# A change to a kernel

A Trainium2 kernel in raw Bass. Each change is traced through the code before it is run; then its result is given, and at the end why.

## The inputs

From the reference program:

~~~python
kernel_name = 'mk_adj_resnorm_d4_adj_r2_8dc669'
~~~

The reference program's inputs, by name, type and shape:

~~~text
x: float32 [32, 256, 256]
adj: float32 [32, 256, 256]
nodemask: bool [32, 256]
L0_gnn_W: float32 [256, 512]
L1_gnn_W1: float32 [256, 256]
L1_gnn_b1: float32 [256]
L1_gnn_W2: float32 [256, 256]
L1_gnn_b2: float32 [256]
L1_gnn_W3: float32 [256, 256]
L1_gnn_b3: float32 [256]
L2_gnn_W_qkv: float32 [256, 1536]
L2_gnn_W_out: float32 [512, 256]
L2_gnn_b_out: float32 [256]
L3_gnn_W_qk: float32 [128, 256]
L3_gnn_W_v: float32 [256, 256]
~~~

## The kernel

This version passes the check below. Parts that the changes do not touch are left out, as marked.

~~~python
from contextlib import ExitStack
import numpy as np
import concourse.bass as bass
from concourse import mybir
F32 = mybir.dt.float32
F32R = mybir.dt.float32r
ALU = mybir.AluOpType
ACT = mybir.ActivationFunctionType
AX = mybir.AxisListType
def graph_blocks_kernel(nc, x_d, adj_d, nodemask, xT_d, adjT_d, w0_d, w123_d, L1_b1, L1_b2, L1_b3, wqkv_d, wout_d,
                        L2_bout, w3_d, out):
    G, N, F = out.shape
# ... lines 13 to 29 left out
    with ctx:
# ... lines 31 to 34 left out
        def sems(name, n=2):
            return [sem(f"{name}_{i}") for i in range(n)]
# ... lines 37 to 73 left out
        x1_pre = sb("x1_pre", [P, NT, F])
        x1 = sb("x1", [P, NT, F])
# ... lines 76 to 78 left out
        x2_pre = sb("x2_pre", [P, NT, F])
        x2 = sb("x2", [P, NT, F])
# ... lines 81 to 92 left out
        x3_pre = sb("x3_pre", [P, NT, F])
        x3 = sb("x3", [P, NT, F])
# ... lines 95 to 106 left out
        x4_pre = sb("x4_pre", [P, NT, F])
        y_sb = sb("y_sb", [P, 2, NT, F])
        wout_raw = y_sb.rearrange("p b t f -> p (b t) f")
# ... lines 110 to 114 left out
        def hid_of(g):
            return x3_pre if g == 1 else hid
# ... lines 117 to 119 left out
        mv = sb("mv", [P, 4, NT, 2])
# ... lines 121 to 148 left out
            return ap.rearrange("p (a b) -> p a b", a=2)
        dma_w0, dma_w123 = sems("dma_w0"), sems("dma_w123", 3)
        (dma_mask, dma_w3, dma_wqkv, dma_wout, dma_biases) = (
            sem(n) for n in ("dma_mask", "dma_w3", "dma_wqkv", "dma_wout", "dma_biases"))
        dma_x, dma_adj, dma_mask_row, dma_out = (sems(n) for n in ("dma_x", "dma_adj", "dma_mask_row", "dma_out"))
        dma_xT, dma_adjT = sems("dma_xT"), sems("dma_adjT")
        pool_const, pool_ident = sem("pool_const"), sem("pool_ident")
        pool_var, pool_rstd = sems("pool_var", 4), sems("pool_rstd", 4)
        pool_minus, pool_centre = sems("pool_minus"), sems("pool_centre")
        act_x3, act_y = sem("act_x3"), sem("act_y")
        (pe_mask, pe_w0, pe_w3, pe_xT, pe_adjT, pe_sup0, pe_self, pe_agg, pe_gcn, pe_x2T, pe_v,
         pe_qk, pe_scores, pe_probT, pe_pv, pe_y, pe_x3T, pe_proj3, pe_adjk, pe_gate_row, pe_gate_col) = (
            sem(n) for n in ("pe_mask", "pe_w0", "pe_w3", "pe_xT", "pe_adjT", "pe_sup0", "pe_self", "pe_agg",
                             "pe_gcn", "pe_x2T", "pe_v", "pe_qk", "pe_scores", "pe_probT", "pe_pv",
                             "pe_y", "pe_x3T", "pe_proj3", "pe_adjk", "pe_gate_row", "pe_gate_col"))
        pe_sup, pe_hid = sems("pe_sup", 3), sems("pe_hid")
        (act_w, act_mask, act_mask_fp, act_xT, act_adjT, act_deg, act_exp_adj, act_minus_big, act_sup0, act_self,
         act_x1_hi, act_x2T, act_v, act_qk, act_exp, act_probT, act_oT, act_x3T, act_qkv3, act_gate_exp,
         act_gate_col) = (
            sem(n) for n in ("act_w", "act_mask", "act_mask_fp", "act_xT", "act_adjT", "act_deg", "act_exp_adj",
                             "act_minus_big", "act_sup0", "act_self", "act_x1_hi", "act_x2T", "act_v", "act_qk",
                             "act_exp", "act_probT", "act_oT", "act_x3T", "act_qkv3", "act_gate_exp",
                             "act_gate_col"))
        act_sup, act_hid, act_hid_hi = sems("act_sup", 3), sems("act_hid"), sems("act_hid_hi")
# ... lines 173 to 185 stand in the diff
        def nth(g, p):
            return min(PAIRS * g + p + 1, PAIRS * G)
        def nth2(g, p, i):
            return min(2 * (PAIRS * g + p) + i + 1, 2 * PAIRS * G)
        def live(g):
# ... lines 191 to 202 stand in the diff
            def fetch(dst, src, g, semaphore):
                sp.dma_start(dst[:, g % 2], src[bass.ds(g, 1)].rearrange("g p n f -> (g p) n f")) \
                    .then_inc(semaphore[g % 2], 16)
            def load_x(g):
                fetch(xT_sb, xT_d, g, dma_xT)
            def load_adjT(g):
                fetch(adjT_sb, adjT_d, g, dma_adjT)
            def load_adj(g):
                fetch(adj_sb, adj_d, g, dma_adj)
            def load_nodes(g):
                fetch(x_sb, x_d, g, dma_x)
                sp.dma_start(mask_row[:, g % 2], nodemask[bass.ds(g, 1)].broadcast_to([P, N])) \
                    .then_inc(dma_mask_row[g % 2], 16)
            def load_rest(g):
                load_adjT(g)
                load_adj(g)
                load_nodes(g)
            def load(g):
                reuse(sp, dve_x1_pre, once(g - 2))
                reuse(sp, dve_adjT, once(g - 2))
                reuse(sp, dve_xT, once(g - 2))
                reuse(sp, dve_adj_sum, once(g - 2))
                reuse(sp, act_deg, once(g - 2))
                reuse(sp, dve_extra, once(g - 2))
                reuse(sp, act_minus_big, once(g - 2))
                load_x(g)
# ... lines 229 to 235 stand in the diff
            load_x(0)
            def load_w0(half):
                sp.dma_start(w0_raw[:, :, (1 - half) * F:(2 - half) * F], w0_d[half]).then_inc(dma_w0[half], 16)
            def load_w123(i):
                sp.dma_start(w123_raw[:, i], w123_d[i]).then_inc(dma_w123[i], 16)
            load_w0(0)
            load_w0(1)
            load_adjT(0)
            load_x(1)
            load_adj(0)
            load_w123(0)
            load_nodes(0)
            load_adjT(1)
            load_w123(1)
            load_w123(2)
            sp.dma_start(b1_col[:, :], L1_b1.rearrange("(k p) -> p k", p=P), allow_slow_non_contiguous=True) \
                .then_inc(dma_biases, 16)
            sp.dma_start(b2_col[:, :], L1_b2.rearrange("(k p) -> p k", p=P), allow_slow_non_contiguous=True) \
                .then_inc(dma_biases, 16)
            sp.dma_start(b3_row[:, :], L1_b3.rearrange("(a f) -> a f", a=1).broadcast_to([P, F])) \
                .then_inc(dma_biases, 16)
            sp.dma_start(bout_row[:, :], L2_bout.rearrange("(a f) -> a f", a=1).broadcast_to([P, F])) \
                .then_inc(dma_biases, 16)
            load_adj(1)
            load_nodes(1)
            sp.dma_start(wqkv_raw[:, :, :], wqkv_d).then_inc(dma_wqkv, 16)
            sp.dma_start(wout_raw[:, :, :], wout_d).then_inc(dma_wout, 16)
            sp.dma_start(w3_raw[:, :, :], w3_d).then_inc(dma_w3, 16)
            for k in range(2, G + 6):
                if live(k):
                    load(k)
                if live(k - 6):
                    store(k - 6)
            for b in range(2):
                sp.wait_ge(dma_out[b], 16 * (G // 2))
        @block.gpsimd
        def _(pool):
            nc.gpsimd.memset(one[:, :], 1.0)
            nc.gpsimd.memset(eps[:, :], LN_EPS)
            nc.gpsimd.memset(minus_half[:, :], -0.5).then_inc(pool_const, 1)
            nc.gpsimd.memset(ident[:, :], 0.0).then_inc(pool_ident, 1)
            pool.wait_ge(pool_ident, 1)
            nc.gpsimd.affine_select(out=ident[:, :], in_=ident[:, :], compare_op=ALU.not_equal, fill=1.0,
                                    base=0, pattern=[[-1, P]], channel_multiplier=1).then_inc(pool_ident, 1)
            pool.wait_ge(pool_const, 1)
            def norm_rstd(k, g):
                if not live(g):
                    return
                pool.wait_ge(dve_mv[k], once(g))
                nc.gpsimd.tensor_tensor(mv[:, k, :, 1], mv[:, k, :, 1], eps[:, :], ALU.add) \
                    .then_inc(pool_var[k], 1)
                pool.wait_ge(pool_var[k], once(g))
                nc.gpsimd.tensor_tensor(rstd[:, k], mv[:, k, :, 1], minus_half[:, :], ALU.pow) \
                    .then_inc(pool_rstd[k], 1)
                if k >= 2:
                    nc.gpsimd.tensor_scalar(minus_mean[:, k - 2], mv[:, k, :, 0], -1.0, None, ALU.mult) \
                        .then_inc(pool_minus[k - 2], 1)
                    pool.wait_ge(pool_minus[k - 2], once(g))
                    pool.wait_ge(pool_rstd[k], once(g))
                    nc.gpsimd.tensor_tensor(centre[:, k - 2], minus_mean[:, k - 2], rstd[:, k], ALU.mult) \
                        .then_inc(pool_centre[k - 2], 1)
            def slot(s):
                norm_rstd(3, s - 4)
                norm_rstd(1, s)
                norm_rstd(2, s - 2)
                norm_rstd(0, s + 1)
            def first_graphs():
                norm_rstd(0, 0)
                norm_rstd(0, 1)
                norm_rstd(1, 0)
                norm_rstd(0, 2)
                norm_rstd(1, 1)
                norm_rstd(1, 2)
                norm_rstd(2, 0)
                norm_rstd(0, 3)
                norm_rstd(2, 1)
                norm_rstd(1, 3)
                norm_rstd(0, 4)
                norm_rstd(3, 0)
                norm_rstd(1, 4)
                norm_rstd(2, 2)
                norm_rstd(0, 5)
# ... lines 318 to 327 left out
        def _(act):
            def copy(dst, src, scale=1.0):
                return nc.scalar.activation(dst, src, ACT.Copy, scale=scale)
            def weight_hi(dst, src):
                return copy(dst, src).then_inc(act_w, 1)
# ... lines 333 to 366 left out
            def degrees(g):
# ... lines 368 to 370 left out
                reuse(act, dve_rdeg, once(g - 1))
# ... lines 372 to 375 left out
            def adj_exp(g):
# ... lines 377 to 379 left out
                reuse(act, dve_extra, once(g - 1))
# ... lines 381 to 392 left out
            def sup0_hi(g):
# ... lines 394 to 399 left out
                else:
                    reuse(act, pe_gcn, once(g - 1))
                    act.wait_ge(pe_sup0, once(g))
                copy(sup_of(g)[0][:, :, :], halves(bank(SUP0))).then_inc(act_sup0, 1)
            def self_copy(g):
# ... lines 405 to 407 left out
                reuse(act, dve_agg, once(g - 1))
                copy(self_part[:, :, :], halves(bank(SELF))).then_inc(act_self, 1)
            def x1_hi(g):
                if not live(g):
                    return
                act.wait_ge(dve_x[0], once(g))
                copy(fT_of(g)[0][:, :, :], x1[:, :, :]).then_inc(act_x1_hi, 1)
# ... lines 415 to 466 left out
                if not live(g):
                    return
                act.wait_ge(pe_pv, nth(g, p))
                copy(oT[0][:, p], bank(PV[p])[:, 0:N]).then_inc(act_oT, 1)
            def x3_hi(g):
                if not live(g):
                    return
                act.wait_ge(pe_x3T, once(g))
                copy(x3T[0][:, :, :], halves(bank(X3T))).then_inc(act_x3T, 1)
            def tail_qkv(g):
                if not live(g):
                    return
                act.wait_ge(pe_proj3, once(g))
                copy(qkv3[:, :, :], bank2(PROJ3)[:, :, 0:L3C]).then_inc(act_qkv3, 1)
            def gate_exps(g):
                if not live(g):
                    return
                act.wait_ge(dve_gate_shift, once(g))
                nc.scalar.activation(gate_exp[:, :], bank(GATE_ROW)[0:1, 0:N], ACT.Exp, bias=gate_shift[:, :],
                                     scale=-1.0, accum_out=gate_sum[:, :]).then_inc(act_gate_exp, 1)
            def gate_column(g):
                if not live(g):
                    return
# ... lines 490 to 496 stand in the diff
                    reuse(act, dve_x4_pre, once(g - 1))
                if k == 3:
                    reuse(act, dma_out[g % 2], 16 * (g // 2))
                src, dst = ((x3_pre, x3), (x4_pre, y_sb[:, g % 2]))[k - 2]
                for t in range(NT):
                    last = nc.scalar.activation(dst[:, t], src[:, t], ACT.Identity,
                                                bias=centre[:, k - 2, t:t + 1], scale=rstd[:, k, t:t + 1])
                last.then_inc(act_y if k == 3 else act_x3, 1)
            def slot(s):
                probs_t(s - 3, 2, 0)
                probs_t(s - 3, 2, 1)
                hidden(0, s - 1)
                hidden_hi(0, s - 1)
                probs_t(s - 3, 3, 0)
                probs_t(s - 3, 3, 1)
                out_hi(s - 3, 2)
                x_hi(s)
                degrees(s)
                exps(s - 2, 0, 0)
                out_hi(s - 3, 3)
                gate_exps(s - 4)
                sup_hi(1, s - 1)
                exps(s - 2, 0, 1)
                qk_hi(s - 2, 2)
                exps(s - 2, 1, 0)
                hidden(1, s - 1)
                hidden_hi(1, s - 1)
                adj_exp(s)
                exps(s - 2, 1, 1)
                mask_bias(s - 1)
                adj_hi(s)
                norm_apply(3, s - 5)
                sup_hi(2, s - 1)
                sup0_hi(s)
                values(s - 2)
                self_copy(s)
                qk_hi(s - 2, 3)
                gate_column(s - 4)
                probs_t(s - 2, 0, 0)
                probs_t(s - 2, 0, 1)
                probs_t(s - 2, 1, 0)
                probs_t(s - 2, 1, 1)
                x2_hi(s - 1)
                norm_apply(2, s - 3)
# ... lines 541 to 548 stand in the diff
                sup_hi(0, s)
                tail_qkv(s - 3)
                out_hi(s - 2, 1)
                qk_hi(s - 1, 1)
            def first_graphs():
                x_hi(0)
                w0_hi(0)
                w0_hi(1)
                adj_hi(0)
                sup0_hi(0)
                x_hi(1)
                degrees(0)
                self_copy(0)
                mask_bias(0)
                adj_exp(0)
                adj_hi(1)
                w123_hi(0)
                w123_hi(1)
                sup0_hi(1)
                self_copy(1)
                x1_hi(0)
                degrees(1)
                w123_hi(2)
                adj_exp(1)
# ... lines 573 to 656 left out
                norm_apply(2, 0)
                x3_hi(0)
# ... lines 659 to 673 left out
                x_hi(4)
                hidden_hi(0, 3)
                out_hi(1, 2)
                out_hi(1, 3)
                adj_hi(4)
                gate_exps(0)
                sup_hi(1, 3)
                exps(2, 0, 0)
                exps(2, 0, 1)
                exps(2, 1, 0)
                exps(2, 1, 1)
                qk_hi(2, 2)
                hidden(1, 3)
                hidden_hi(1, 3)
                self_copy(4)
                adj_exp(4)
                sup_hi(2, 3)
                mask_bias(3)
                sup0_hi(4)
                values(2)
                qk_hi(2, 3)
                gate_column(0)
                probs_t(2, 0, 0)
                probs_t(2, 0, 1)
# ... lines 698 to 706 stand in the diff
                out_hi(2, 1)
                exps(2, 3, 0)
                qk_hi(3, 0)
                exps(2, 3, 1)
                sup_hi(0, 4)
                tail_qkv(1)
                qk_hi(3, 1)
            def last_graphs():
                probs_t(G - 2, 2, 0)
                probs_t(G - 2, 2, 1)
                probs_t(G - 2, 3, 0)
                probs_t(G - 2, 3, 1)
                qk_hi(G - 1, 2)
                norm_apply(3, G - 4)
                exps(G - 1, 0, 0)
                out_hi(G - 2, 2)
                exps(G - 1, 0, 1)
                out_hi(G - 2, 3)
                exps(G - 1, 1, 0)
                exps(G - 1, 1, 1)
                gate_exps(G - 3)
                qk_hi(G - 1, 3)
                probs_t(G - 1, 0, 0)
                gate_column(G - 3)
                probs_t(G - 1, 0, 1)
                probs_t(G - 1, 1, 0)
# ... lines 733 to 745 stand in the diff
                probs_t(G - 1, 2, 1)
                probs_t(G - 1, 3, 0)
                probs_t(G - 1, 3, 1)
                out_hi(G - 1, 2)
# ... lines 750 to 762 stand in the diff
                slot(s)
            last_graphs()
        @block.vector
        def _(dve):
            V_ = nc.vector
            def f32(ap):
                return ap.bitcast(F32)
            def lo(dst, src, hi_part):
                return V_.tensor_tensor(dst, src, f32(hi_part), ALU.subtract)
            def weight_lo(dst, src, hi_part, number, last=True):
                dve.wait_ge(act_w, number)
                step = lo(dst, src, hi_part)
                if last:
                    step.then_inc(dve_w, 1)
            def wqkv_lo(k):
                for i in range(3):
                    weight_lo(wqkv[1][:, k, i].rearrange("p (h d) -> p h d", d=D),
                              wqkv_raw[:, k].rearrange("p (h i d) -> p i h d", i=3, d=D)[:, i],
                              wqkv[0][:, k, i].rearrange("p (h d) -> p h d", d=D), W_QKV + k, last=i == 2)
            def w0_lo(half):
                cols = slice((1 - half) * F, (2 - half) * F)
                weight_lo(w0[1][:, :, cols], w0_raw[:, :, cols], w0[0][:, :, cols], W0 + half)
            def w123_lo(i):
                weight_lo(w123[1][:, i], w123_raw[:, i], w123[0][:, i], W1 + i)
# ... lines 787 to 790 left out
            def norm_sums(k, src):
                for t in range(NT):
                    last = V_.bn_stats(out=bn[:, k, t], in_=src[:, t])
                last.then_inc(dve_bn[k], 1)
            def norm_stats(k, g):
                if not live(g):
                    return
                if k == 0:
                    dve.wait_ge(dve_x1_pre, once(g))
                if k == 1:
                    dve.wait_ge(dve_x2_pre, once(g))
                if k == 2:
                    dve.wait_ge(dve_x3_pre, once(g))
                if k == 3:
                    dve.wait_ge(dve_x4_pre, once(g))
                norm_sums(k, (x1_pre, x2_pre, x3_pre, x4_pre)[k])
            def norm_mean(k, g):
                if not live(g):
                    return
                dve.wait_ge(dve_bn[k], once(g))
                for t in range(NT):
                    last = V_.bn_aggr(out=mv[:, k, t], in_=bn[:, k, t])
                last.then_inc(dve_mv[k], 1)
            def norm_apply(k, g):
# ... lines 815 to 825 stand in the diff
                dve.wait_ge(act_xT, once(g))
                lo(fT_of(g)[1][:, :, :], xT_sb[:, g % 2], fT_of(g)[0][:, :, :]).then_inc(dve_xT, 1)
            def adj_lo(g):
                if not live(g):
                    return
                dve.wait_ge(act_adjT, once(g))
                lo(adjT[1][:, g % ADJS], adjT_sb[:, g % 2], adjT[0][:, g % ADJS]).then_inc(dve_adjT, 1)
            def degrees(g):
                if not live(g):
                    return
                dve.wait_ge(act_deg, once(g))
                V_.tensor_scalar(rdeg[:, :], deg[:, :], DEG_EPS, None, ALU.max).then_inc(dve_deg, 1)
                dve.wait_ge(dve_deg, once(g))
                V_.reciprocal(rdeg[:, :], rdeg[:, :]).then_inc(dve_rdeg, 1)
            def adj_sum(g):
                if not live(g):
                    return
                dve.wait_ge(act_exp_adj, once(g))
                V_.tensor_tensor(exp_adj[:, :, :], exp_adj[:, :, :], adj_sb[:, g % 2], ALU.add) \
                    .then_inc(dve_adj_sum, 1)
            def adj_extra(g):
                if not live(g):
                    return
# ... lines 849 to 851 left out
                reuse(dve, dve_prob, nth2(g - 2, 3, 1))
# ... lines 853 to 863 left out
            def aggregate(g):
# ... lines 865 to 869 left out
                for t in range(NT):
                    last = V_.scalar_tensor_tensor(out=x1_pre[:, t], in0=bank(AGG)[:, t * F:(t + 1) * F],
# ... lines 872 to 874 left out
            def relu_residual(g):
# ... lines 876 to 879 left out
                V_.scalar_tensor_tensor(out=x1_pre[:, :, :], in0=x1_pre[:, :, :], scalar=0.0, in1=x_sb[:, g % 2],
                                        op0=ALU.max, op1=ALU.add).then_inc(dve_x1_pre, 1)
            def bias_sum(dst, src, row):
                return V_.tensor_tensor(dst, src, row[:, :].unsqueeze(1).broadcast_to([P, NT, F]), ALU.add)
            def x1_bias(g):
# ... lines 885 to 888 left out
                bias_sum(x1_b3[:, :, :], x1[:, :, :], b3_row).then_inc(dve_x1_b3, 1)
            def x2_bias(g):
                if not live(g):
                    return
                bias_sum(x2_bout[:, g % 2], x2[:, :, :], bout_row).then_inc(dve_x2_bout, 1)
            def x1_lo(g):
# ... lines 895 to 897 left out
                lo(fT_of(g)[1][:, :, :], x1[:, :, :], fT_of(g)[0][:, :, :]).then_inc(dve_x1_lo, 1)
            def sup_lo(layer, g):
# ... lines 900 to 902 left out
                lo(sup_of(g)[1][:, :, :], halves(bank(SUP[layer])), sup_of(g)[0][:, :, :]).then_inc(dve_sup[layer], 1)
            def hidden_lo(layer, g):
# ... lines 905 to 907 left out
                lo(hidT_of(g)[1][:, :, :], hid_of(g)[:, :, :], hidT_of(g)[0][:, :, :]).then_inc(dve_hid[layer], 1)
            def gcn_out(g):
# ... lines 910 to 912 left out
                V_.tensor_tensor(x2_pre[:, :, :], halves(bank(GCN)), x1_b3[:, :, :], ALU.add) \
                    .then_inc(dve_x2_pre, 1)
            def x2_lo(g):
                if not live(g):
                    return
                dve.wait_ge(act_x2T, once(g))
                lo(x2T[1][:, :, :], halves(bank(X2T)), x2T[0][:, :, :]).then_inc(dve_x2T, 1)
# ... lines 920 to 934 left out
                last.then_inc(dve_scores, 1)
            def recip_sums(g, p):
                if not live(g):
                    return
                dve.wait_ge(act_exp, nth2(g, p, 1))
                dve.wait_ge(act_exp, nth2(g, p, 0))
                V_.reciprocal(rsum[:, p % 2], psum_exp[:, p % 2]).then_inc(dve_rsum, 1)
            def probs(g, p, h):
                if not live(g):
                    return
                if h == 0:
                    dve.wait_ge(dve_rsum, nth(g, p))
                for i in range(NT):
                    last = V_.scalar_tensor_tensor(out=prob[:, p % 2, i, h], in0=prob[:, p % 2, i, h],
                                                   scalar=rsum[:, p % 2, h, i:i + 1], in1=extra[:, g % 2, i],
                                                   op0=ALU.mult, op1=ALU.add)
                last.then_inc(dve_prob, 1)
            def out_lo(g, p):
                if not live(g):
                    return
                dve.wait_ge(act_oT, nth(g, p))
                lo(oT[1][:, p], bank(PV[p])[:, 0:N], oT[0][:, p]).then_inc(dve_oT, 1)
            def attention_out(g):
# ... lines 958 to 964 stand in the diff
            def x3_lo(g):
                if not live(g):
                    return
                dve.wait_ge(act_x3T, once(g))
                lo(x3T[1][:, :, :], halves(bank(X3T)), x3T[0][:, :, :]).then_inc(dve_x3T, 1)
            def tail_k(g):
                if not live(g):
                    return
                dve.wait_ge(act_qkv3, once(g))
                V_.tensor_copy(k3[:, :, 0], qkv3[:, :, D:2 * D]).then_inc(dve_k3_hi, 1)
                dve.wait_ge(dve_k3_hi, once(g))
                lo(k3[:, :, 1], qkv3[:, :, D:2 * D], k3[:, :, 0]).then_inc(dve_k3, 1)
            def tail_gate(g):
                if not live(g):
                    return
                dve.wait_ge(pe_adjk, once(g))
                for t in range(NT):
                    last = V_.tensor_tensor_reduce(
                        out=gate_junk[:, t], in0=bank(ADJK)[:, t * P:(t + 1) * P].rearrange("p (a d) -> p a d", a=2),
                        in1=qkv3[:, t, 0:D].unsqueeze(1).broadcast_to([P, 2, D]), scale=-QK_SCALE, scalar=0.0,
                        op0=ALU.mult, op1=ALU.add, accum_out=minus_gate[:, t:t + 1])
                last.then_inc(dve_gate, 1)
            def gate_maximum(g):
                if not live(g):
                    return
                dve.wait_ge(pe_gate_row, once(g))
                V_.tensor_reduce(gate_shift[:, :], bank(GATE_ROW)[0:1, 0:N], AX.X, ALU.min).then_inc(dve_gate_shift, 1)
            def gate_probs(g):
                if not live(g):
                    return
                dve.wait_ge(act_gate_exp, once(g))
                V_.reciprocal(gate_rsum[:, :], gate_sum[:, :]).then_inc(dve_gate_rsum, 1)
                dve.wait_ge(dve_gate_rsum, once(g))
                V_.tensor_scalar(gate_prob[:, :], gate_exp[:, :], gate_rsum[:, :], None, ALU.mult) \
                    .then_inc(dve_gate_prob, 1)
            def tail_out(g):
# ... lines 1001 to 1008 stand in the diff
                                                   op0=ALU.mult, op1=ALU.add)
                last.then_inc(dve_x4_pre, 1)
            def slot(s):
                scores(s - 4, 0, 0)
                hidden_lo(0, s - 3)
                scores(s - 4, 0, 1)
                out_lo(s - 5, 2)
                gate_maximum(s - 6)
                x1_bias(s - 3)
                out_lo(s - 5, 3)
                gate_probs(s - 6)
                scores(s - 4, 1, 0)
                sup_lo(1, s - 3)
                x_lo(s - 2)
                scores(s - 4, 1, 1)
                recip_sums(s - 4, 0)
                qk_lo(s - 4, 2)
                probs(s - 4, 0, 0)
                probs(s - 4, 0, 1)
                degrees(s - 2)
                hidden_lo(1, s - 3)
                adj_sum(s - 2)
                recip_sums(s - 4, 1)
                probs(s - 4, 1, 0)
                attention_out(s - 5)
                adj_lo(s - 2)
                sup_lo(2, s - 3)
                norm_stats(2, s - 5)
                probs(s - 4, 1, 1)
                gcn_out(s - 3)
                sup0_lo(s - 2)
                norm_mean(2, s - 5)
                norm_stats(1, s - 3)
                norm_mean(1, s - 3)
                aggregate(s - 2)
                relu_residual(s - 2)
                norm_apply(1, s - 3)
                qk_lo(s - 4, 3)
                tail_out(s - 6)
                norm_stats(0, s - 2)
# ... lines 1049 to 1056 stand in the diff
                x3_lo(s - 5)
                out_lo(s - 4, 0)
                recip_sums(s - 4, 2)
                x1_lo(s - 2)
                probs(s - 4, 2, 0)
                qk_lo(s - 3, 0)
                probs(s - 4, 2, 1)
                recip_sums(s - 4, 3)
                tail_k(s - 5)
                sup_lo(0, s - 2)
                out_lo(s - 4, 1)
                norm_mean(3, s - 6)
                probs(s - 4, 3, 0)
                probs(s - 4, 3, 1)
                x2_bias(s - 3)
                qk_lo(s - 3, 1)
                tail_gate(s - 5)
                adj_extra(s - 2)
            def first_graphs():
                x_lo(0)
                w0_lo(0)
                w0_lo(1)
                adj_lo(0)
                sup0_lo(0)
# ... lines 1081 to 1088 left out
                norm_apply(0, 0)
# ... lines 1090 to 1105 left out
                norm_apply(0, 1)
# ... lines 1107 to 1115 left out
                norm_apply(1, 0)
# ... lines 1117 to 1119 left out
                x2_lo(0)
# ... lines 1121 to 1146 left out
                norm_apply(0, 2)
# ... lines 1148 to 1155 left out
                norm_apply(1, 1)
# ... lines 1157 to 1159 left out
                x2_lo(1)
# ... lines 1161 to 1173 left out
            def last_graphs():
# ... lines 1175 to 1205 left out
                norm_apply(1, G - 2)
# ... lines 1207 to 1213 left out
                norm_apply(0, G - 1)
                x2_lo(G - 2)
# ... lines 1216 to 1265 left out
                norm_apply(1, G - 1)
# ... lines 1267 to 1269 left out
                x2_lo(G - 1)
# ... lines 1271 to 1281 left out
                qk_lo(G - 1, 0)
                qk_lo(G - 1, 1)
                out_lo(G - 2, 1)
                tail_k(G - 3)
                scores(G - 1, 0, 0)
                qk_lo(G - 1, 2)
                scores(G - 1, 0, 1)
                tail_gate(G - 3)
                scores(G - 1, 1, 0)
                out_lo(G - 2, 2)
                scores(G - 1, 1, 1)
                recip_sums(G - 1, 0)
                gate_maximum(G - 3)
                out_lo(G - 2, 3)
                probs(G - 1, 0, 0)
                probs(G - 1, 0, 1)
                recip_sums(G - 1, 1)
                attention_out(G - 2)
                gate_probs(G - 3)
                probs(G - 1, 1, 0)
                probs(G - 1, 1, 1)
                qk_lo(G - 1, 3)
                norm_stats(2, G - 2)
                tail_out(G - 3)
# ... lines 1306 to 1311 stand in the diff
                x3_lo(G - 2)
                norm_stats(3, G - 3)
                probs(G - 1, 2, 0)
                probs(G - 1, 2, 1)
                recip_sums(G - 1, 3)
                norm_mean(3, G - 3)
                probs(G - 1, 3, 0)
                probs(G - 1, 3, 1)
                tail_k(G - 2)
                out_lo(G - 1, 0)
                out_lo(G - 1, 1)
                tail_gate(G - 2)
                out_lo(G - 1, 2)
# ... lines 1325 to 1335 stand in the diff
                tail_k(G - 1)
# ... lines 1337 to 1345 stand in the diff
            last_graphs()
        @block.tensor
        def _(pe):
            mm = nc.tensor.matmul
            HI, LO = 0, 1
            ALL = ((0, 0), (0, 1), (1, 0))
            LEFT_LATE = (((0, 0), (0, 1)), ((1, 0),))
            RIGHT_LATE = (((0, 0), (1, 0)), ((0, 1),))
            def product(dst, terms, passes=ALL, opens=True, closes=True):
                steps = [(left[a], right[b]) for left, right in terms for a, b in passes]
                for n, (left, right) in enumerate(steps):
                    last = mm(dst, left, right, start=opens and n == 0, stop=closes and n == len(steps) - 1)
                return last
            def cut(parts, *index):
                return [a[index] for a in parts]
            A = slice(None)
            def block_of(i, size=P):
                return slice(i * size, (i + 1) * size)
            def transpose_tiles(dst, src):
                for r in range(2):
                    for t in range(2):
                        last = nc.tensor.transpose(dst[:, r * N + t * P:r * N + (t + 1) * P],
                                                   src[:, t, block_of(r)], ident[:, :])
# ... lines 1369 to 1372 left out
            def nodes_product(dst, left, right, part, late=LEFT_LATE):
                for t in range(NT):
                    last = product(dst[:, t * F:(t + 1) * F],
# ... lines 1376 to 1387 left out
            def support0(g, part):
                if not live(g):
                    return
                if part == HI:
                    weights(g, W0)
                    reuse(pe, act_oT, nth(g - 3, 3))
                    pe.wait_ge(act_xT, once(g))
                    reuse(pe, dve_oT, nth(g - 3, 3))
# ... lines 1396 to 1400 left out
            def self_product(g):
# ... lines 1402 to 1405 left out
                reuse(pe, act_self, once(g - 1))
# ... lines 1407 to 1409 left out
            def aggregate(g, part):
                if not live(g):
                    return
                if part == HI:
# ... lines 1414 to 1416 left out
                    reuse(pe, dve_scores, nth2(g - 2, 0, 1))
# ... lines 1418 to 1422 left out
            def mix(g, part):
                if not live(g):
                    return
                if part == HI:
                    pe.wait_ge(act_x1_hi, once(g))
                    reuse(pe, dve_x2_pre, once(g - 1))
# ... lines 1429 to 1433 left out
            def support(layer, g, part):
                if not live(g):
                    return
                if part == HI:
                    weights(g, W1 + layer)
                    if layer == 2:
                        reuse(pe, dve_qk, nth(g - 1, layer))
# ... lines 1441 to 1444 left out
                else:
                    if layer == 1:
                        pe.wait_ge(dve_hid[0], once(g))
                    if layer == 2:
                        pe.wait_ge(dve_hid[1], once(g))
# ... lines 1450 to 1452 left out
            def hidden(layer, g, part):
                if not live(g):
                    return
                if part == HI:
                    pe.wait_ge(act_sup[layer], once(g))
                    if layer == 0:
                        weights(g, W1)
                        reuse(pe, act_qkv3, once(g - 3))
                else:
                    pe.wait_ge(dve_sup[layer], once(g))
# ... lines 1463 to 1468 left out
            def gcn_out(g, part):
# ... lines 1470 to 1473 left out
                else:
                    pe.wait_ge(dve_sup[2], once(g))
# ... lines 1476 to 1478 left out
            def x2_transpose(g):
                if not live(g):
                    return
                pe.wait_ge(dve_x[1], once(g))
                transpose_tiles(bank(X2T), x2).then_inc(pe_x2T, 1)
# ... lines 1484 to 1501 left out
            def qk(g, p):
# ... lines 1503 to 1505 left out
                if (p, g) == (2, 31):
                    reuse(pe, act_qkv3, once(g - 2))
                    pe.wait_ge(dve_x2T, once(g))
                else:
                    pe.wait_ge(dve_x2T, once(g))
                    if p == 1:
                        reuse(pe, dve_oT, nth(g - 1, p - 1))
                    if p == 2:
                        reuse(pe, act_oT, nth(g - 1, p))
                        reuse(pe, dve_oT, nth(g - 1, p))
# ... lines 1516 to 1521 left out
            def scores(g, p):
# ... lines 1523 to 1527 left out
                else:
                    pe.wait_ge(dve_qk, nth(g, p))
                    if p == 0:
                        reuse(pe, act_probT, nth2(g - 1, p + 2, 1))
                    if p == 1:
                        reuse(pe, dve_oT, nth(g - 1, p))
                    if p == 3:
                        pe.wait_ge(act_probT, nth2(g, p - 3, 1))
                    if p == 2:
                        reuse(pe, act_gate_col, once(g - 2))
# ... lines 1538 to 1546 left out
            def probs_t(g, p, h):
# ... lines 1548 to 1551 left out
                else:
# ... lines 1553 to 1560 left out
                    if p == 3 and h == 1:
                        reuse(pe, act_qkv3, once(g - 1))
# ... lines 1563 to 1578 left out
                    if p == 2:
                        pe.wait_ge(act_hid[0], once(g + 2))
                for k in range(NT):
                    for h in range(2):
                        last = mm(bank(PV[p])[h * D:(h + 1) * D, 0:N], v_sb[:, k, (2 * p + h) * D:(2 * p + h + 1) * D],
                                  probT[:, p % 2, h, k], start=k == 0, stop=k == NT - 1)
                last.then_inc(pe_pv, 1)
            def project_out(g, part):
                if not live(g):
                    return
                if part == HI:
                    weights(g, W_OUT)
                    pe.wait_ge(dve_oT, nth(g, 2))
                    pe.wait_ge(dve_oT, nth(g, 1))
                    pe.wait_ge(dve_oT, nth(g, 0))
                else:
                    pe.wait_ge(dve_oT, nth(g, 3))
                for t in range(NT):
                    last = product(bank(Y)[:, t * F:(t + 1) * F],
                                   [(cut(oT, A, p, block_of(t)), cut(wout, A, p)) for p in ((0, 1, 2), (3,))[part]],
                                   opens=part == HI and t == 0, closes=part == LO and t == NT - 1)
                if part == LO:
                    last.then_inc(pe_y, 1)
            def x3_transpose(g):
# ... lines 1603 to 1609 stand in the diff
                    return
                if part == HI:
                    weights(g, W_LAST)
                    pe.wait_ge(act_x3T, once(g))
                    pe.wait_ge(dve_scores, nth2(g + 1, 3, 1))
                else:
                    pe.wait_ge(dve_x3T, once(g))
                for t in range(NT):
                    last = product(bank(PROJ3 + t)[:, 0:L3C],
                                   [(cut(x3T, A, k, block_of(t)), cut(w3, A, k)) for k in range(FT)],
                                   LEFT_LATE[part], opens=part == HI, closes=part == LO)
                if part == LO:
                    last.then_inc(pe_proj3, 1)
            def tail_adj_k(g):
                if not live(g):
                    return
                pe.wait_ge(dve_k3, once(g))
                for t in range(NT):
                    at = t * P
                    for k in range(NT):
                        mm(bank(ADJK)[:, at:at + 2 * D], adjT[0][:, g % ADJS, k, block_of(t)],
                           k3[:, k].rearrange("p a d -> p (a d)"), start=k == 0, stop=False)
                    for k in range(NT):
                        last = mm(bank(ADJK)[:, at:at + D], adjT[1][:, g % ADJS, k, block_of(t)], k3[:, k, 0],
# ... lines 1634 to 1643 left out
            def gate_column(g):
                if not live(g):
                    return
                pe.wait_ge(dve_gate_prob, once(g))
# ... lines 1648 to 1942 left out
~~~

## The check

Each version is built for the chip and then run in the instruction-level simulator with its race detector on. The run must end, and the outputs must be finite and agree with the reference within bounds. A version can fail by a data race, a semaphore race, a deadlock, NaN or inf, wrong values, a read of memory that it has not written, or a refusal by the build. The simulator fills memory that was never written with NaN and refuses most reads of bytes that still belong to an earlier tile.

## Change 1, to the kernel above

~~~diff
--- before.py
+++ after.py
@@ -173,13 +173,13 @@
         (dve_w, dve_xT, dve_adjT, dve_deg, dve_rdeg, dve_adj_sum, dve_extra, dve_sup0, dve_agg, dve_x1_pre,
          dve_x1_b3, dve_x1_lo, dve_x2_pre, dve_x2_bout, dve_x2T, dve_qk, dve_scores, dve_rsum, dve_prob, dve_oT,
          dve_x3_pre, dve_x3T, dve_k3_hi, dve_k3, dve_gate,
-         dve_gate_shift, dve_gate_rsum, dve_gate_prob, dve_x4_pre) = (
+         dve_gate_shift, dve_gate_rsum, dve_gate_prob, dve_x4_pre, dve_y) = (
             sem(n) for n in ("dve_w", "dve_xT", "dve_adjT", "dve_deg", "dve_rdeg", "dve_adj_sum", "dve_extra",
                              "dve_sup0", "dve_agg", "dve_x1_pre", "dve_x1_b3", "dve_x1_lo", "dve_x2_pre",
                              "dve_x2_bout", "dve_x2T", "dve_qk", "dve_scores", "dve_rsum", "dve_prob", "dve_oT",
                              "dve_x3_pre", "dve_x3T", "dve_k3_hi", "dve_k3", "dve_gate", "dve_gate_shift",
-                             "dve_gate_rsum", "dve_gate_prob", "dve_x4_pre"))
-        dve_sup, dve_hid, dve_x = sems("dve_sup", 3), sems("dve_hid"), sems("dve_x")
+                             "dve_gate_rsum", "dve_gate_prob", "dve_x4_pre", "dve_y"))
+        dve_sup, dve_hid, dve_x = sems("dve_sup", 3), sems("dve_hid"), sems("dve_x", 3)
         dve_bn, dve_mv = sems("dve_bn", 4), sems("dve_mv", 4)
         def once(g):
             return min(g + 1, G)
@@ -191,12 +191,23 @@
             return 0 <= g < G
         def loaded(g):
             return 16 * (g // 2 + 1)
+        def x3_done(eng, g):
+            if g < ACT_X3:
+                reuse(eng, act_x3, once(g))
+            else:
+                eng.wait_ge(dve_x[2], g - ACT_X3 + 1)
+        def y_done(eng, g):
+            if g < ACT_Y:
+                reuse(eng, act_y, once(g))
+            else:
+                eng.wait_ge(dve_y, g - ACT_Y + 1)
         def reuse(eng, semaphore, n):
             if n > 0:
                 eng.wait_ge(semaphore, n)
         W0, W1, W2, W3TH, W_QKV, W_OUT, W_LAST = 1, 3, 4, 5, 6, 8, 9
         BIAS_DMAS = 4
         FIRST, LAST = 5, G + 1
+        ACT_X3, ACT_Y = G - 2, G - 3
         block = ctx.enter_context(nc.Block())
         @block.sync
         def _(sp):
@@ -229,7 +240,7 @@
                 load_rest(g)
             def store(g):
                 b = g % 2
-                sp.wait_ge(act_y, once(g))
+                y_done(sp, g)
                 sp.dma_start(out_d[bass.ds(g, 1)].rearrange("g p n f -> (g p) n f"), y_sb[:, b]) \
                     .then_inc(dma_out[b], 16)
             sp.dma_start(mask_all_u8[:, :], nodemask).then_inc(dma_mask, 16)
@@ -490,7 +501,7 @@
                 act.wait_ge(pe_gate_col, once(g))
                 copy(gate_col[:, :], bank(GATE_COL)[:, 0:NT]).then_inc(act_gate_col, 1)
             def norm_apply(k, g):
-                if not live(g):
+                if not live(g) or g >= (ACT_X3 if k == 2 else ACT_Y):
                     return
                 act.wait_ge(pool_centre[k - 2], once(g))
                 if k == 2:
@@ -541,8 +552,8 @@
                 exps(s - 2, 2, 0)
                 exps(s - 2, 2, 1)
                 out_hi(s - 2, 0)
+                x3_hi(s - 3)
                 x1_hi(s)
-                x3_hi(s - 3)
                 exps(s - 2, 3, 0)
                 qk_hi(s - 1, 0)
                 exps(s - 2, 3, 1)
@@ -698,9 +709,9 @@
                 x2_hi(3)
                 probs_t(2, 1, 0)
                 probs_t(2, 1, 1)
+                norm_apply(2, 1)
                 exps(2, 2, 0)
                 exps(2, 2, 1)
-                norm_apply(2, 1)
                 x3_hi(1)
                 x1_hi(4)
                 out_hi(2, 0)
@@ -733,13 +744,11 @@
                 probs_t(G - 1, 1, 1)
                 exps(G - 1, 2, 0)
                 exps(G - 1, 2, 1)
-                norm_apply(2, G - 2)
                 x3_hi(G - 2)
                 exps(G - 1, 3, 0)
                 values(G - 1)
                 exps(G - 1, 3, 1)
                 tail_qkv(G - 2)
-                norm_apply(3, G - 3)
                 out_hi(G - 1, 0)
                 out_hi(G - 1, 1)
                 probs_t(G - 1, 2, 0)
@@ -750,13 +759,10 @@
                 out_hi(G - 1, 3)
                 gate_exps(G - 2)
                 gate_column(G - 2)
-                norm_apply(2, G - 1)
                 x3_hi(G - 1)
                 tail_qkv(G - 1)
-                norm_apply(3, G - 2)
                 gate_exps(G - 1)
                 gate_column(G - 1)
-                norm_apply(3, G - 1)
             masks()
             first_graphs()
             for s in range(FIRST, LAST):
@@ -815,11 +821,15 @@
                 if not live(g):
                     return
                 dve.wait_ge(pool_rstd[k], once(g))
-                src, dst = ((x1_pre, x1), (x2_pre, x2))[k]
+                src, dst = ((x1_pre, x1), (x2_pre, x2), (x3_pre, x3), (x4_pre, y_sb[:, g % 2]))[k]
+                if k == 2:
+                    dve.wait_ge(dve_x4_pre, once(g - 1))
+                if k == 3:
+                    dve.wait_ge(dma_out[g % 2], 16 * (g // 2))
                 for t in range(NT):
                     last = V_.tensor_scalar(dst[:, t], src[:, t], mv[:, k, t, 0:1], rstd[:, k, t:t + 1],
                                             ALU.subtract, ALU.mult)
-                last.then_inc(dve_x[k], 1)
+                last.then_inc(dve_y if k == 3 else dve_x[k], 1)
             def x_lo(g):
                 if not live(g):
                     return
@@ -958,7 +968,7 @@
                 if not live(g):
                     return
                 dve.wait_ge(pe_y, once(g))
-                reuse(dve, act_x3, once(g - 1))
+                x3_done(dve, g - 1)
                 dve.wait_ge(dve_x2_bout, once(g))
                 V_.tensor_tensor(x3_pre[:, :, :], halves(bank(Y)), x2_bout[:, g % 2], ALU.add) \
                     .then_inc(dve_x3_pre, 1)
@@ -1001,8 +1011,8 @@
                 if not live(g):
                     return
                 dve.wait_ge(act_gate_col, once(g))
-                reuse(dve, act_y, once(g - 1))
-                dve.wait_ge(act_x3, once(g))
+                y_done(dve, g - 1)
+                x3_done(dve, g)
                 for t in range(NT):
                     last = V_.scalar_tensor_tensor(out=x4_pre[:, t], in0=qkv3[:, t, 2 * D:L3C],
                                                    scalar=gate_col[:, t:t + 1], in1=x3[:, t],
@@ -1049,8 +1059,8 @@
                 norm_mean(0, s - 2)
                 scores(s - 4, 2, 0)
                 scores(s - 4, 2, 1)
+                x2_lo(s - 3)
                 norm_apply(0, s - 2)
-                x2_lo(s - 3)
                 scores(s - 4, 3, 0)
                 scores(s - 4, 3, 1)
                 norm_stats(3, s - 6)
@@ -1306,6 +1316,7 @@
                 norm_mean(2, G - 2)
                 scores(G - 1, 2, 0)
                 scores(G - 1, 2, 1)
+                norm_apply(2, G - 2)
                 scores(G - 1, 3, 0)
                 scores(G - 1, 3, 1)
                 recip_sums(G - 1, 2)
@@ -1325,11 +1336,13 @@
                 out_lo(G - 1, 3)
                 gate_maximum(G - 2)
                 x2_bias(G - 1)
+                norm_apply(3, G - 3)
                 gate_probs(G - 2)
                 attention_out(G - 1)
                 norm_stats(2, G - 1)
                 norm_mean(2, G - 1)
                 tail_out(G - 2)
+                norm_apply(2, G - 1)
                 x3_lo(G - 1)
                 norm_stats(3, G - 2)
                 norm_mean(3, G - 2)
@@ -1337,9 +1350,11 @@
                 tail_gate(G - 1)
                 gate_maximum(G - 1)
                 gate_probs(G - 1)
+                norm_apply(3, G - 2)
                 tail_out(G - 1)
                 norm_stats(3, G - 1)
                 norm_mean(3, G - 1)
+                norm_apply(3, G - 1)
             first_graphs()
             for s in range(FIRST, LAST):
                 slot(s)
@@ -1603,7 +1618,7 @@
                 if not live(g):
                     return
                 pe.wait_ge(dve_scores, nth2(g + 1, 2, 1))
-                pe.wait_ge(act_x3, once(g))
+                x3_done(pe, g)
                 transpose_tiles(bank(X3T), x3).then_inc(pe_x3T, 1)
             def tail_project(g, part):
                 if not live(g):
~~~

### Trace

1. The diff, in order.
- Semaphores: adds `dve_y` and a third `dve_x`.
- Helpers: adds `x3_done`, `y_done`, `ACT_X3 = G - 2`, `ACT_Y = G - 3`.
- `store`: waits through `y_done`.
- ACT `norm_apply`: returns early for k=2, g>=G-2 and for k=3, g>=G-3.
- ACT slot: `x3_hi` goes before `x1_hi`. ACT first graphs: `norm_apply(2, 1)` goes before two `exps`. ACT last graphs: five `norm_apply` calls are gone.
- DVE `norm_apply`: gains k=2 (x3_pre to x3) and k=3 (x4_pre to `y_sb`), reading `mv` and `rstd`.
- `attention_out` and `tail_out`: use the helpers.
- DVE slot: `x2_lo` goes before `norm_apply(0, ...)`. DVE last graphs: gains five applies.
- PE `x3_transpose`: waits through `x3_done`.

2. Are the new names bound before use? `x3_done` calls `reuse`, defined after it, and reads `ACT_X3`, also set later. Both are closures called inside the engine blocks, after the assignments. The new semaphores are created beside the others. This closes.

3. Is every graph normalised exactly once? The line `(p, g) == (2, 31)` suggests G=32, so `ACT_X3`=30 and `ACT_Y`=29. ACT slots run s=5..32: k=2 reaches graph 29 at s=32, and k=3 reaches graph 27. Then `norm_apply(3, G - 4)` does graph 28. DVE does k=2 for 30 and 31, and k=3 for 29, 30 and 31. Coverage is complete.

4. Counts. `x3_done` for g=30 asks `dve_x[2]`>=1, and for g=31 asks >=2. `y_done` for 29, 30, 31 asks 1, 2, 3. For g=29 on ACT, act_x3>=30 is met by 30 increments. Each semaphore has one incrementing engine. `store(28)` uses act_y>=29, which is met after graph 28. The counts agree.

5. Could the DVE tail deadlock? The printed order is `tail_out(29)`, apply(2,30), apply(3,29), `attention_out(31)`, `tail_out(30)`, apply(2,31), apply(3,30), `tail_out(31)`, stats, mean, apply(3,31). Apply(2,30) waits `dve_x4_pre`>=30, which comes from `tail_out(29)` before it. `attention_out(31)` waits dve_x[2]>=1, already issued. `tail_out(30)` wants `y_done` of 29, which is apply(3,29), before it. Apply(2,31) wants x4_pre>=31, from `tail_out(30)`. `tail_out(31)` wants dve_y>=2, from apply(3,30). No self-wait is out of order.

6. Overwrites of `y_sb`. Apply(3,29) waits dma_out[1]>=16*14=224; odd graphs 1..27 are 14 stores. Apply(3,30) waits dma_out[0]>=240; even graphs 0..28 are 15 stores. Apply(3,31) waits dma_out[1]>=240, which includes graph 29. Each slot is drained before it is rewritten.

7. Overwrites of x3. Apply(2,30) writes x3, which PE read in `x3_transpose(29)` and DVE read in `tail_out(29)`. The latter is covered by the x4_pre wait. `tail_out(29)` waited `act_gate_col`, which lies downstream of `pe_x3T` through x3_hi, the projection and the gate. Graph 31 repeats this. The operands are fp32 SBUF tensors with [P,1] scalars, the form already used for k=0 and 1.

8. The moved calls. With `x2_lo` first, DVE waits act_x2T, which needs `dve_x[1]` from `norm_apply(1, s - 3)` earlier in the slot. ACT's `x2_hi` precedes `x1_hi`. `x3_hi` before `x1_hi` needs PE to issue the x3 transpose before the x1-dependent products. The PE slot order is left out, so this cannot be closed. The printed first graphs already issue `x3_hi(1)` before `x1_hi(4)`.

9. What did the removed ACT applies order? They waited `pool_centre[k - 2]`. DVE's version waits only `pool_rstd[k]`. In Pool's `norm_rstd` for k>=2, after the rstd instruction comes `tensor_scalar(minus_mean[:, k - 2], mv[:, k, :, 0], -1.0, ...)`, a read of `mv`. Its completion is shown by `pool_minus` or `pool_centre`, not by `pool_rstd`. The next `bn_aggr` writes both columns of `mv[:, k, t]`, and `norm_mean` waits only `dve_bn[k]`. Is each late read ordered before the next write?

10. k=2, graph 30 read against `norm_mean(2, 31)`. Apply(3,29) on DVE lies before `attention_out(31)` and waits pool_rstd[3]>=30. Pool's slot order would give (2,30) at s=32 and (3,29) at s=33. Between them Pool itself waited `pool_minus[0]`>=31 before the centre product. The read is therefore complete before that rstd increment, and this pair is ordered.

11. k=3, graph 29 read against `norm_mean(3, 30)`. Apply(2,31) comes earlier on DVE and waits pool_rstd[2]>=32. Pool's slot order would give (3,29) and then (2,31) in s=33, after its own `pool_minus[1]` wait. This is ordered too.

12. k=3, graph 30 read against `norm_mean(3, 31)`. Pool runs (3,30): var, rstd (pool_rstd[3] to 31), then the minus-mean read of `mv[:, 3, :, 0]` (pool_minus[1] to 31), then centre. DVE passes apply(3,30) on pool_rstd[3]>=31 and goes on to:
- `tail_out(31)`, waiting act_gate_col, dve_y>=2 and dve_x[2]>=2;
- stats, waiting dve_x4_pre;
- `norm_mean(3, 31)`, waiting dve_bn[3]>=32 and writing `mv[:, 3]`.

No wait here reaches pool_minus[1]=31 or any later Pool instruction.

13. Could another path supply the edge? ACT's pool_centre waits end at graph 28 for k=3. The act_gate_col chain runs through PE and `gate_probs`, with no Pool wait for this value. A later Pool increment cannot help: Pool's only remaining norm is (3,31), which waits dve_mv[3]>=32, produced by the very write in question. Nor can (2,31) come after (3,30) on Pool: apply(2,31) precedes `norm_mean(3, 30)` on DVE, so that order would hang. Pool's left-out tail therefore cannot close this.

14. Does the rstd wait imply the read, as the next instruction of one queue? No. The increment of rstd fires at rstd's completion, before the minus-mean instruction finishes. The Trainium skill's architecture overview says engines run in parallel and synchronise only through semaphores. In time the DVE write probably falls late, so values would likely be right, yet nothing orders the two accesses.

15. Weighing. Counts, output slots and x3 reuse hold. The PE order behind step 8 is unseen and looks harmless. The firm fault is the unordered pair on `mv[:, 3, :, 0]`: Pool's graph G-2 read against DVE's `bn_aggr` write for G-1. It exists on every schedule as a missing edge, so the forecast is a data race report. The remaining doubt is whether the detector flags a pair so far apart in time.

Verdict before the run: it fails with a data race (chance of passing: 14 in 100).

### Result

The version failed with a data race.

~~~text
RaceCondition: Single-core race (core 0)
WRITE(mv) without proper synchronization with prior op READ(mv) which is Pool instruction #389, but this WRITE is only synchronized with Pool instructions through #388.
Prior Instruction I-1268 :  PL TensorScalarPtr out=[dt.float32@minus_mean_set+2:[[4, 128], [1, 2]]] in=[dt.float32@mv_set+12:[[16, 128], [2, 2]], -1] op0=AluOpType.mult reverse0=False op1=AluOpType.bypass reverse1=False apply_transpose=False is_tensor_scalar_addr=False is_scalar_tensor_tensor=False is_tensor_tensor_scan=False negate_second_output=False  update:S[pool_minus_1]++1
Current Instruction I-10662 : DVE BNStatsAggregate wait:S[dve_bn_3]>=32 out=[dt.float32@mv_set+12:[[16, 128], [1, 2]]] in=[dt.float32@bn_set+36:[[48, 128], [1, 6]]] 
~~~

## Trying a fix

Step 12 found it: Pool #389 is the `minus_mean` read of `mv[:, 3, :, 0]` for graph G-2. The flagged `bn_aggr` waits `dve_bn_3`>=32, and DVE is synchronised only through #388. `norm_apply` must also wait `pool_minus`; mending it there covers both k=2 and k=3.

~~~diff
--- before.py
+++ after.py
@@ -822,4 +822,6 @@
                     return
                 dve.wait_ge(pool_rstd[k], once(g))
+                if k >= 2:
+                    dve.wait_ge(pool_minus[k - 2], once(g))
                 src, dst = ((x1_pre, x1), (x2_pre, x2), (x3_pre, x3), (x4_pre, y_sb[:, g % 2]))[k]
                 if k == 2:
~~~

Apply(3, 30) now waits for `pool_minus[1]` at 31, and it precedes `norm_mean(3, 31)` on DVE, so the read is ordered before the write. Pool issues that increment after rstd with no further wait on DVE, so no deadlock is added. The next increment needs a later `dve_mv[3]`, hence no semaphore race. The output slots and x3 reuse were traced sound. A second fault in the few remaining instructions is the main risk. Chance of passing: 90 in 100.

The patched version passed the check.

The pass confirms that the added `pool_minus` wait supplies the missing order, though the patched version was not run on a chip. It cures the fault and keeps the applies on DVE. It gives up the freedom of those five applies to start before the `minus_mean` product, whose value DVE does not use. The wait could also stand in `norm_mean`, before `bn_aggr`, for the previous graph. The k=2 half was not tested alone. No `bn_aggr` for the same k follows the two applies of graph G-1, so their wait guards no overwrite of `mv`.

## Why change 1 failed

The rule comes from the message: an engine's write needs a synchronisation that reaches another engine's earlier read of the same bytes. The Trainium skill's architecture overview agrees that engines synchronise through semaphores.

Before the change, `tail_out(G - 1)` waited `act_y` for graph 30, which ACT gave only after `pool_centre[1]`, downstream of the read.

The order is missing on a chip too, but the racing read feeds only `centre`, which no apply of that graph reads any longer. Outputs should be unharmed (not run).

The trace in hindsight. The forecast before the run was right. Steps 9 and 12 decided it, and step 13 properly excludes a later Pool increment as cover. Step 9's "waits only `pool_rstd[k]`" holds only of Pool's semaphores, since the DVE apply also waits `dve_x4_pre` or `dma_out`.

Steps 10 and 11 place (3,29) and (2,31) at "s=33" although Pool's loop range is left out. The message names a different pair and does not confirm them; in the patched version the added wait orders both pairs without that placement. Step 8 rests on the unseen PE order, and the patched version's pass settles it for the simulator. Step 3 infers G=32, which the count in the message supports. Step 15's doubt about the detector is settled. Step 14 argues from timing and misses that the racing value has no consumer left.

To carry over. When a consumer moves to another engine and waits an earlier semaphore of the producer's chain, list the producer's later reads of shared buffers and check that some remaining wait still covers each before the next overwrite. Work left without a consumer can still race.
